# A change to a kernel

A Trainium2 kernel in Tile for eight cores. Each change is traced through the code before it is run; then its result is given, and at the end why.

## The inputs

From the reference program:

~~~python
kernel_name = 'mk_adaln_d1_jaxref_r4_08ee38'
~~~

The reference program's inputs, by name, type and shape, before any split over the cores:

~~~text
L0_attn_x: bfloat16 [4, 1024, 256]
L0_attn_wq: bfloat16 [256, 256]
L0_attn_bq: bfloat16 [256]
L0_attn_wk: bfloat16 [256, 256]
L0_attn_bk: bfloat16 [256]
L0_attn_wv: bfloat16 [256, 256]
L0_attn_bv: bfloat16 [256]
L0_attn_wg: bfloat16 [256, 256]
L0_attn_bg: bfloat16 [256]
L0_attn_wo: bfloat16 [256, 256]
L0_attn_bo: bfloat16 [256]
L0_attn_wd: bfloat16 [16, 256]
L0_attn_bd: bfloat16 [16]
L0_attn_gamma: bfloat16 [256]
L0_attn_beta: bfloat16 [256]
L0_ffn_norm_weight: bfloat16 [256]
L0_ffn_router_w: bfloat16 [8, 256]
L0_ffn_sw1: bfloat16 [256, 1024]
L0_ffn_sb1: bfloat16 [1024]
L0_ffn_sw2: bfloat16 [1024, 256]
L0_ffn_sb2: bfloat16 [256]
L0_ffn_ew1: bfloat16 [8, 256, 1024]
L0_ffn_eb1: bfloat16 [8, 1024]
L0_ffn_ew2: bfloat16 [8, 1024, 256]
L0_ffn_eb2: bfloat16 [8, 256]
L0_c: bfloat16 [4, 256]
L0_wmod: bfloat16 [256, 1536]
~~~

## The kernel

This version passes the check below. Parts that the changes do not touch are left out, as marked.

~~~python
import math
from contextlib import ExitStack, nullcontext
import ml_dtypes
import numpy as np
import concourse.bass as bass
import concourse.tile as tile
from concourse import mybir
from concourse.replica_groups import get_cc_xor_peer_info
from concourse.kernels.custom_comms.mesh import tile_mesh_allgather_device
F32 = mybir.dt.float32
BF = mybir.dt.bfloat16
I32 = mybir.dt.int32
U32 = mybir.dt.uint32
ACTF = mybir.ActivationFunctionType
ALU = mybir.AluOpType
AX = mybir.AxisListType
GROUPS = [list(range(8))]
BATCH = ("core_a", "core_b")
L_MIN = 1e-30
L_MAX = 1e30
ALPHA = 0.95
def input_shard_spec():
    d = {"L0_c": (BATCH, None), "L0_attn_x": (BATCH, None, None)}
    for n in ("wq", "wk", "wv", "wg", "wd"):
        d["L0_attn_" + n] = ("hbm", None)
    for n in ("bq", "bk", "bv", "bg", "bd", "gamma", "beta"):
        d["L0_attn_" + n] = ("hbm",)
    return d
def _tables():
# ... lines 30 to 32 left out
    for g in range(2):
        for j in range(4):
            for d in range(16):
                f = 16 * (4 * g + j)
                pad[f + d, g, 0, j, d] = 1.0
                if d % 2 == 0:
                    pad[f + d + 1, g, 1, j, d] = -1.0
                else:
                    pad[f + d - 1, g, 1, j, d] = 1.0
    kone = np.zeros((128, 1), np.float32)
# ... lines 43 to 55 left out
    small2 = np.concatenate([np.tile(np.arange(64.0), (128, 8)), (p[:, None] < p[None, :])], 1).astype(ml_dtypes.bfloat16)
    dlt = (p[:, None] + 128 * np.arange(7)[None, :]).astype(np.float32)
    dpos4 = 4.0 * np.maximum(p[:, None] - p[None, :], 0)
    f32t = np.concatenate(
        [dlt, (128.0 - p)[:, None], kone, np.tile(np.arange(8.0), (128, 1)), dpos4, np.ones((128, 128)) / 16384.0], 1
# ... lines 61 to 63 left out
class _InOrder:
    def __init__(self, tc, eng):
        self._tc, self._eng, self._last = tc, eng, None
    def __getattr__(self, name):
        fn = getattr(self._eng, name)
        def call(*a, **k):
            if self._last is None:
                self._last = fn(*a, **k)
            else:
                with self._tc.issue_after(self._last.ins):
                    self._last = fn(*a, **k)
            return self._last
        return call
def kernel(tc, ins, outs):
    nc = tc.nc
    g_ = lambda n: ins["L0_" + n]
    out = outs[0]
    V, A, G, T = nc.vector, nc.scalar, nc.gpsimd, nc.tensor
# ... lines 82 to 87 left out
    with (
        tc.tile_pool(name="const", bufs=1) as cp,
        tc.tile_pool(name="wts", bufs=1) as wp,
        tc.tile_pool(name="work", bufs=2) as sp,
        tc.tile_pool(name="psS", bufs=2, space=bass.MemoryType.PSUM) as psS,
        tc.tile_pool(name="psO", bufs=2, space=bass.MemoryType.PSUM) as psO,
        tc.tile_pool(name="psG", bufs=2, space=bass.MemoryType.PSUM) as psG,
        ExitStack() as stack,
    ):
        def gen(name, dtype=F32):
            return psG.tile([128, 512 if dtype == F32 else 1024], dtype, name=name, tag="gen")
        def big(name, dtype=F32):
            return psS.tile([128, 1024 if dtype == F32 else 2048], dtype, name=name, tag="S")
        pid = nc.sync.partition_id()
        par = pid & 1
        attn_scope = tc.tile_pool(name="attn", bufs=1)
        ap = attn_scope.__enter__()
        setup = tc.tile_pool(name="setup", bufs=1)
        up = setup.__enter__()
        xf = g_("attn_x")
        xt = up.tile([128, 8, 256], BF, name="xt")
        small = cp.tile([128, small_np.shape[1]], BF, name="small")
        small2 = cp.tile([128, small2_np.shape[1]], BF, name="small2")
        f32t = cp.tile([128, f32_np.shape[1]], F32, name="f32t")
        ropet = ap.tile([128, 2, 1024], BF, name="ropet")
        wl = [up.tile([128, 256], BF, name=f"wl{i}") for i in range(4)]
        wmodA = up.tile([128, 2, 512], BF, name="wmodA")
        wmodB = ap.tile([128, 2, 1024], BF, name="wmodB")
        cT = up.tile([128, 2], BF, name="cT")
        bqk = up.tile([128, 2], BF, name="bqk")
        wdl = up.tile([8, 256], BF, name="wdl")
        brow = ap.tile([128, 2, 128], BF, name="brow")
        bdr = up.tile([128, 8], BF, name="bdr")
        gbr = ap.tile([128, 2, 128], BF, name="gbr")
        def bcast(ap1d, n):
            return ap1d.unsqueeze(0).to_broadcast([n, ap1d.shape[0]])
        xflat = xf[:, :, :].rearrange("b t e -> (b t) e")
        for i in range(4):
# ... lines 126 to 132 left out
        for i, n in enumerate(("bq", "bk")):
            nc.sync.dma_start(out=bqk[:, i:i + 1], in_=g_("attn_" + n)[:].unsqueeze(1))
        nc.sync.dma_start(out=f32t[:], in_=f32_d[:, :])
        nc.sync.dma_start(out=ropet[:], in_=rope_d[:, :].rearrange("p (s t) -> p s t", s=2))
        nc.sync.dma_start(out=wl[2][:], in_=g_("attn_wv")[:, :])
        nc.sync.dma_start(out=wl[3][:], in_=g_("attn_wg")[:, :])
# ... lines 139 to 142 left out
        nc.sync.dma_start(out=wmodB[:], in_=g_("wmod")[:, 512:1536].rearrange("(k p) n -> p k n", p=128))
        nc.sync.dma_start(out=gbr[:, 0, :], in_=bcast(g_("attn_gamma")[:], 128))
        nc.sync.dma_start(out=gbr[:, 1, :], in_=bcast(g_("attn_beta")[:], 128))
        xo = cp.tile([128, 4, 256], BF, name="xo")
        nc.sync.dma_start(out=xo[:], in_=xflat[bass.ds(par * 512, 512), :].rearrange("(t p) e -> p t e", p=128))
        wol = cp.tile([128, 2, 2, 128], BF, name="wol")
        wo_v = g_("attn_wo")[:, :].rearrange("(t p) e -> p t e", p=128)
        for gg in range(2):
            off = par * 128 if gg == 0 else (1 - par) * 128
            nc.sync.dma_start(out=wol[:, :, gg, :], in_=wo_v[:, :, bass.ds(off, 128)])
        nc.sync.dma_start(out=small2[:], in_=small2_d[:, :])
        rwl = cp.tile([8, 256], BF, name="rwl")
        nc.sync.dma_start(out=rwl[:], in_=g_("ffn_router_w")[:, :])
        b1l = cp.tile([72, 128], BF, name="b1l")
        nc.sync.dma_start(out=b1l[0:64, :], in_=g_("ffn_eb1")[:, :].rearrange("e (j p) -> (e j) p", p=128))
        nc.sync.dma_start(out=b1l[64:72, :], in_=g_("ffn_sb1")[:].rearrange("(j p) -> j p", p=128))
        b2l = cp.tile([9, 256], BF, name="b2l")
        nc.sync.dma_start(out=b2l[0:8, :], in_=g_("ffn_eb2")[:, :])
        nc.sync.dma_start(out=b2l[8:9, :], in_=g_("ffn_sb2")[:].unsqueeze(0))
        nwl = cp.tile([128, 2], BF, name="nwl")
        nc.sync.dma_start(out=nwl[:], in_=g_("ffn_norm_weight")[:].rearrange("(k p) -> p k", p=128))
        nw = cp.tile([128, 2], F32, name="nw")
        bo = cp.tile([128, 256], BF, name="bo")
        nc.sync.dma_start(out=bo[:], in_=bcast(g_("attn_bo")[:], 128))
        w1 = wp.tile([128, 9, 2, 1024], BF, name="w1")
        w2 = wp.tile([128, 9, 8, 256], BF, name="w2")
        for e in [8] + list(range(8)):
            s1 = g_("ffn_sw1")[:, :] if e == 8 else g_("ffn_ew1")[e, :, :]
            s2 = g_("ffn_sw2")[:, :] if e == 8 else g_("ffn_ew2")[e, :, :]
            nc.sync.dma_start(out=w1[:, e, :, :], in_=s1.rearrange("(k p) n -> p k n", p=128))
            nc.sync.dma_start(out=w2[:, e, :, :], in_=s2.rearrange("(k p) n -> p k n", p=128))
# ... lines 174 to 185 left out
        dummy = cp.tile([128, 512], BF, name="dummy")
        V.memset(dummy[:], 0.5)
        cst = cp.tile([128, 8], F32, name="cst")
# ... lines 189 to 191 left out
        kTall = ap.tile([128, 8, 1024], BF, name="kTm")
        kTm = [[kTall[:, 4 * g + j, :] for j in range(4)] for g in range(2)]
        qaug = [ap.tile([128, 8, 4, 32], BF, name=f"qaug{g}") for g in range(2)]
        v1 = ap.tile([128, 8, 8, 17], BF, name="v1")
# ... lines 196 to 202 left out
        def rsqrt_act(dst, src, eps, n, scale=1.0, tag="rs"):
            t = sp.tile([128, n], F32, name=tag, tag=tag)
            A.activation(t[:], src, ACTF.Ln, bias=eps, scale=scale)
            A.activation(dst, t[:], ACTF.Exp, scale=-0.5)
        def sigmoid_act(dst, src, n, tag):
            t = sp.tile([128, n], F32, name=tag, tag=tag)
            V.tensor_scalar(t[:], src, -1.0, 40.0, ALU.mult, ALU.min)
            A.activation(t[:], t[:], ACTF.Exp)
            A.activation(t[:], t[:], ACTF.Ln, bias=ONE)
            A.activation(dst, t[:], ACTF.Exp, scale=-1.0)
        WT = [ap.tile([128, 2, 512], BF, name=f"WT{i}") for i in range(2)]
        def make_WT(i):
            for k in range(2):
                pw = gen("pw")
                T.matmul(pw[:], wl[i][:, 128 * k:128 * k + 128], pad, start=True, stop=True)
                A.activation(WT[i][:, k, :], pw[:], ACTF.Copy)
        xh = up.tile([128, 8, 256], BF, name="xh")
        stt = up.tile([128, 8, 6], F32, name="stt")
        mv = up.tile([128, 8, 2], F32, name="mv")
        rstd = up.tile([128, 8], F32, name="rstd")
        hT = ap.tile([128, 2, 1024], BF, name="hT")
        sg = up.tile([128, 2], F32, name="sg")
        def warm(n, pool=None):
            pd_ = psO.tile([128, 512], F32, name="pwarm", tag="og") if pool is None else big("pwarm")
            for _ in range(n):
                T.matmul(pd_[:, 0:512], dummy[:, 0:128], dummy[:], start=True, stop=True)
        warm(11)
        def fill(n, rhs):
            wtile = psO.tile([128, 512], F32, name="pfill", tag="og")
            for _ in range(n):
                T.matmul(wtile[:, 0:256], dummy[:, 0:128], rhs, start=True, stop=True)
        nmr = up.tile([128, 8], F32, name="nmr")
        scT = up.tile([128, 2], BF, name="scT")
        sac = cp.tile([128, 4], F32, name="sac")
        bcol = cp.tile([128, 4, 2], F32, name="bcol")
        scB = ap.tile([128, 2, 128], BF, name="scB")
        QTall = ap.tile([128, 2, 1024], BF, name="QTall")
        QT = [QTall[:, g, :] for g in range(2)]
        QTa = [ap.tile([128, 1024], BF, name=f"QTa{g}") for g in range(2)]
        ksq = [ap.tile([128, 2], F32, name=f"ksq{g}") for g in range(2)]
        def proj_a(g, i, hf):
            sl = slice(512 * hf, 512 * hf + 512)
            pp = gen("pp0")
            for k in range(2):
                T.matmul(pp[:], WT[i][:, k, 256 * g:256 * g + 128], hT[:, k, sl], start=(k == 0), stop=(k == 1))
            t1 = sp.tile([128, 512], BF, name="t1", tag="t1", bufs=3)
            V.scalar_tensor_tensor(t1[:], pp[:], bcol[:, 2 * g, i:i + 1], ropet[:, 0, sl], ALU.add, ALU.mult)
            return t1
        def proj_b(g, i, hf, t1):
            sl = slice(512 * hf, 512 * hf + 512)
            pp = gen("pp1")
            for k in range(2):
                T.matmul(pp[:], WT[i][:, k, 256 * g + 128:256 * g + 256], hT[:, k, sl], start=(k == 0), stop=(k == 1))
            t2 = sp.tile([128, 512], BF, name="t2", tag="t2", bufs=3)
            V.scalar_tensor_tensor(t2[:], pp[:], bcol[:, 2 * g + 1, i:i + 1], ropet[:, 1, sl], ALU.add, ALU.mult)
            if i == 0:
                V.tensor_tensor(QT[g][:, sl], t1[:], t2[:], ALU.add)
            else:
                k_rows(g, sl, t1, t2)
                junk = sp.tile([128, 512], BF, name="junk", tag="junk", bufs=1)
                V.scalar_tensor_tensor(junk[:], t1[:], 1.0, t1[:], ALU.mult, ALU.mult, accum_out=ksq[g][:, hf:hf + 1])
        def k_rows(g, sl, t1, t2):
            for j in range(4):
                r = slice(32 * j, 32 * j + 32)
                eng = G if j > 0 else V
                eng.tensor_tensor(kTm[g][j][r, sl], t1[r, :], t2[r, :], ALU.add)
        def first_mm(i, hf):
            pb = [big("pp")[:, 0:512], psO.tile([128, 512], F32, name="pp1", tag="og")[:]]
            for r in range(2):
                for k in range(2):
                    T.matmul(pb[r], WT[i][:, k, 128 * r:128 * r + 128], hT[:, k, 512 * hf:512 * hf + 512], start=(k == 0), stop=(k == 1))
            return pb
        def first_t0(i, pb):
            t0 = sp.tile([128, 512], BF, name="t0", tag="t0")
            A.activation(t0[:], pb[0], ACTF.Identity, bias=bcol[:, 0, i:i + 1])
            return t0
        def k_bits(g):
            kb = sp.tile([128, 2, 4], BF, name="kb", tag="kb")
            for hf in range(2):
                V.tensor_scalar(kb[:, hf, :], blk, ksq[g][:, hf:hf + 1], None, ALU.mult)
            return kb
        def first_rope(i, hf, pb, t0, rows=True):
            sl = slice(512 * hf, 512 * hf + 512)
            t1 = sp.tile([128, 512], BF, name="t1", tag="t1", bufs=3)
            t2 = sp.tile([128, 512], BF, name="t2", tag="t2", bufs=3)
            V.scalar_tensor_tensor(t2[:], pb[1], bcol[:, 1, i:i + 1], ropet[:, 1, sl], ALU.add, ALU.mult)
            V.tensor_tensor(t1[:], t0[:], ropet[:, 0, sl], ALU.mult)
            if i == 0:
                V.tensor_tensor(QT[0][:, sl], t1[:], t2[:], ALU.add)
            elif rows:
                k_rows(0, sl, t1, t2)
            return t1, t2
        def first_ksq(hf, t0):
            junk = sp.tile([128, 512], BF, name="junk", tag="junk", bufs=1)
            A.activation(junk[:], t0[:], ACTF.Square, accum_out=ksq[0][:, hf:hf + 1])
        pn2s = [None, None]
        def q_norm_mm(g, q2, kb):
            pn2 = gen("pn2")
            for t in range(8):
                T.matmul(pn2[:, 4 * t:4 * t + 4], q2[:, 128 * t:128 * t + 128], blk, start=(t == 0), stop=True, skip_group_check=True)
            for hf in range(2):
                T.matmul(pn2[:, 32:36], ones_bf, kb[:, hf, :], start=False, stop=(hf == 1), skip_group_check=True)
            return pn2
        def q_norm_fin(g, pn2):
            k2 = sp.tile([128, 4], F32, name="k2", tag="k2")
            V.tensor_copy(k2[:], pn2[:, 32:36])
            pr = sp.tile([128, 8, 4], F32, name="pr", tag="pr")
            V.tensor_tensor(pr[:], pn2[:, 0:32].rearrange("p (t j) -> p t j", j=4), k2[:].unsqueeze(1).to_broadcast([128, 8, 4]), ALU.mult)
            A.activation(pr[:], pr[:], ACTF.Ln, bias=TINY, scale=1.0 / 1024.0)
            A.activation(qaug[g][:, :, :, 16], pr[:], ACTF.Exp, scale=0.5, bias=LNA)
        def q_square(g):
            q2 = sp.tile([128, 1024], BF, name="q2", tag="q2", bufs=1)
            V.tensor_tensor(q2[:], QT[g], QT[g], ALU.mult)
            return q2, k_bits(g)
        def q_shift(g):
            qa = qaug[g]
            pq = gen("pq", BF)
            for t in range(8):
                T.transpose(pq[:, 128 * t:128 * t + 128], qa[:, t, :, :].rearrange("p j c -> p (j c)"), ident)
            for hf in range(2):
                sl = slice(512 * hf, 512 * hf + 512)
                V.tensor_tensor(QTa[g][:, sl], QT[g][:, sl], pq[:, sl], ALU.add)
        hm = up.tile([128, 2], F32, name="hm")
        hmb = up.tile([128, 2, 128], BF, name="hmb")
        z = up.tile([128, 8], F32, name="z")
        pd = up.tile([128, 8], F32, name="pd")
        ld = ap.tile([128, 8], F32, name="ld")
        WvgT = ap.tile([128, 2, 256], BF, name="WvgT")
        wdT = up.tile([128, 2, 8], BF, name="wdT")
        Dh = ap.tile([128, 8, 128], BF, name="Dh")
        def decay_diag(h):
            (V if h == 0 else G).tensor_scalar(Dh[:, h, :], dpos4, ld[:, h:h + 1], None, ALU.mult)
        facl = up.tile([128, 8, 8], F32, name="facl")
        fac = ap.tile([128, 8, 8], F32, name="fac")
        Dq = fac[:, 7, :]
        ld4 = ap.tile([128, 8], F32, name="ld4")
        Vd = ap.tile([128, 28, 8, 17], BF, name="Vd")
        dbase = [0, 7, 13, 18, 22, 25, 27]
        def v_decay(g, d):
            n = 7 - d
            V.tensor_tensor(
                Vd[:, dbase[d]:dbase[d] + n, 4 * g:4 * g + 4, :],
                v1[:, d + 1:8, 4 * g:4 * g + 4, :],
                fac[:, d, 4 * g:4 * g + 4].unsqueeze(2).unsqueeze(1).to_broadcast([128, n, 4, 17]),
                ALU.mult,
            )
        last_mm = [None]
        def scores_of(kx, qx, dx, kt):
            ps = big("ps")
            tail = None
            for hf in range(2):
                diag = kt // 4 == hf
                tail = T.matmul(ps[:, 512 * hf:512 * hf + 512], kx[:, 128 * kt:128 * kt + 128], qx[:, 512 * hf:512 * hf + 512], start=True, stop=not diag, skip_group_check=True)
                if diag:
                    tail = T.matmul(ps[:, 128 * kt:128 * kt + 128], ident, dx, start=False, stop=True, skip_group_check=True)
            last_mm[0] = tail
            return ps
        def scores(h, kt):
            g, j = h // 4, h % 4
            return scores_of(kTm[g][j], QTa[g][:], Dh[:, h, :], kt)
        def aggr(t):
            V.bn_aggr(mv[:, t, :], stt[:, t, :])
        def x_hat(t):
            if t == 1:
                A.activation(xh[:, t, :], xt[:, t, :], ACTF.Identity, scale=rstd[:, t:t + 1], bias=nmr[:, t:t + 1])
            else:
                V.tensor_scalar(xh[:, t, :], xt[:, t, :], mv[:, t, 0:1], rstd[:, t:t + 1], ALU.subtract, ALU.mult)
        def w_mm(i):
            pws = [gen("pw"), gen("pw")]
            for k in range(2):
                T.matmul(pws[k][:], wl[i][:, 128 * k:128 * k + 128], pad, start=True, stop=True)
            return pws
        def w_out(i, k, pws):
            A.activation(WT[i][:, k, :], pws[k][:], ACTF.Copy)
        def flip(hf):
            px = [big("pxa", BF), psO.tile([128, 1024], BF, name="pxb", tag="og")]
            for t in range(4):
                for k in range(2):
                    T.transpose(px[k][:, 128 * t:128 * t + 128], xh[:, 4 * hf + t, 128 * k:128 * k + 128], ident)
            return px
        def h_in(hf, px, k):
            dst, src = hT[:, k, 512 * hf:512 * hf + 512], px[k][:, 0:512]
            if k == 0:
                A.activation(dst, src, ACTF.Identity, scale=sac[:, 2 + k:3 + k], bias=sac[:, k:k + 1])
            else:
                V.tensor_scalar(dst, src, sac[:, 2 + k:3 + k], sac[:, k:k + 1], ALU.mult, ALU.add)
        def v_mm(hf):
            pvv = gen("pvv") if hf == 0 else psO.tile([128, 512], F32, name="pvv1", tag="og")
            T.matmul(pvv[:].rearrange("p (t n) -> p t n", t=4), ones_bf[0:1, :], brow[0:1, 0, :].unsqueeze(1).to_broadcast([1, 4, 128]), start=True, stop=False, skip_group_check=True)
            for t4 in range(4):
                for k in range(2):
                    T.matmul(pvv[:, 128 * t4:128 * t4 + 128], hT[:, k, 512 * hf + 128 * t4:512 * hf + 128 * t4 + 128], WvgT[:, k, 0:128], start=False, stop=(k == 1), skip_group_check=True)
            return pvv
        def v_out(hf, pvv):
            dst, src = v1[:, 4 * hf:4 * hf + 4, :, 0:16], pvv[:].rearrange("p (t h c) -> p t h c", t=4, c=16)
            if hf == 0:
                A.activation(dst, src, ACTF.Copy)
            else:
                V.tensor_copy(dst, src)
        V, A, T = _InOrder(tc, nc.vector), _InOrder(tc, nc.scalar), _InOrder(tc, nc.tensor)
# ... lines 403 to 410 left out
        V.tensor_tensor(scT[:], cT[:], sg[:], ALU.mult)
        G.tensor_copy(scB[:], scT[:].unsqueeze(2).to_broadcast([128, 2, 128]))
        V.scalar_tensor_tensor(nmr[:, 0:4], mv[:, 0:4, 0], -1.0, rstd[:, 0:4], ALU.mult, ALU.mult)
        x_hat(1)
# ... lines 415 to 419 left out
        V.bn_stats(stt[:, 6, :], xt[:, 6, :])
        pm = gen("pm")
        for ch in range(4):
            for k in range(2):
# ... lines 424 to 435 left out
        w_out(0, 1, pws)
        V.tensor_copy(bcol[:].rearrange("p a b -> p (a b)"), pm[:, 8:16])
        for g in range(2):
            V.tensor_tensor(bcol[:, 2 * g, 1:2], bcol[:, 2 * g, 1:2], kone, ALU.add)
        for t in (4, 5, 6, 7):
            x_hat(t)
# ... lines 442 to 448 left out
        tq0 = first_t0(0, pq0)
        pv = gen("pv", BF)
        for k in range(2):
            for i in range(2):
# ... lines 453 to 457 left out
        pq1 = first_mm(0, 1)
        pz = gen("pz")
        for k in range(2):
            for t in range(8):
# ... lines 462 to 464 left out
        V.tensor_tensor(hm[:], hm[:], sac[:, 0:2], ALU.add)
        V.tensor_copy(hmb[:], hm[:].unsqueeze(2).to_broadcast([128, 2, 128]))
        tq1 = first_t0(0, pq1)
        pk0 = first_mm(1, 0)
        first_rope(0, 1, pq1, tq1)
        q2s = sp.tile([128, 1024], BF, name="q2", tag="q2", bufs=1)
# ... lines 471 to 479 left out
        sgz = sp.tile([128, 8], F32, name="sgz", tag="sgz")
        V.tensor_scalar(sgz[:], z[:], -1.0, 40.0, ALU.mult, ALU.min)
        k_rows(0, slice(0, 512), *t12)
        first_ksq(1, tk1)
        A.activation(sgz[:], sgz[:], ACTF.Exp)
# ... lines 485 to 494 left out
        A.activation(ld[:], pd[:], ACTF.Ln, scale=-1.0, bias=ONE)
        k_rows(0, slice(512, 1024), *t12)
        v_out(0, pvv0)
        pvv1 = v_mm(1)
        decay_diag(0)
        V.tensor_tensor(facl[:, 0:7, :], ld[:].unsqueeze(1).to_broadcast([128, 7, 8]), dlt.unsqueeze(2).to_broadcast([128, 7, 8]), ALU.mult)
        V.tensor_scalar(facl[:, 7, :], ld[:], d128, None, ALU.mult)
        V.tensor_scalar(ld4[:], ld[:], 4.0, None, ALU.mult)
        A.activation(fac[:], facl[:], ACTF.Exp)
        q_shift(0)
        sq_ = [scores(0, 0), scores(0, 1)]
        v_out(1, pvv1)
        for d in range(7):
            v_decay(0, d)
        V, A, T = nc.vector, nc.scalar, nc.tensor
        decay_diag(1)
        bc = cp.tile([128, 1024], F32, name="bc")
        gabo = cp.tile([128, 256], F32, name="gabo")
        def mod_rows(ch):
            pr = gen("pmr")
            for k in range(2):
                T.matmul(pr[:], scB[:, k, :], wmodB[:, k, 512 * ch:512 * ch + 512], start=(k == 0), stop=(k == 1))
            V.tensor_copy(bc[:, 512 * ch:512 * ch + 512], pr[:])
        def mod_floor():
            G.tensor_scalar(bc[:, 512:768], bc[:, 512:768], 1.0, None, ALU.add)
            for c0 in (0, 768):
                sgn = sp.tile([128, 256], F32, name="sgn", tag="sgn", bufs=1)
# ... lines 522 to 529 left out
            for q in range(2):
                G.tensor_tensor(w2[:, 8, 4 * q:4 * q + 4, :], w2[:, 8, 4 * q:4 * q + 4, :], bc[:, 768:1024].unsqueeze(1).to_broadcast([128, 4, 256]), ALU.mult)
        setup.__exit__(None, None, None)
        ptp = stack.enter_context(tc.tile_pool(name="pt", bufs=3, reuse_waits="tile"))
        slp = ptp
        krow = ptp.tile([128, 1024], F32, name="krow", bufs=1)
        nc.sync.dma_start(out=krow[:], in_=krow_d[:, :])
        gt = ap.tile([128, 8, 128], BF, name="gt")
        gz = ap.tile([128, 8, 128], BF, name="gz")
        ge = ap.tile([128, 8, 128], F32, name="ge")
        def g_half(hf):
            pg = gen("pgt")
            for t4 in range(4):
                for k in range(2):
                    T.matmul(pg[:, 128 * t4:128 * t4 + 128], hT[:, k, 512 * hf + 128 * t4:512 * hf + 128 * t4 + 128], WvgT[:, k, 128:256], start=(k == 0), stop=(k == 1), skip_group_check=True)
            V.tensor_tensor(gz[:, 4 * hf:4 * hf + 4, :], pg[:].rearrange("p (t c) -> p t c", t=4), brow[:, 1, :].unsqueeze(1).to_broadcast([128, 4, 128]), ALU.add)
            e = ge[:, 4 * hf:4 * hf + 4, :]
            V.tensor_scalar(e, gz[:, 4 * hf:4 * hf + 4, :], -1.0, 40.0, ALU.mult, ALU.min)
        def g_exp():
            A.activation(ge[:], ge[:], ACTF.Exp)
        def g_add():
            V.tensor_scalar(ge[:], ge[:], 1.0, None, ALU.add)
        def g_rec(t):
            V.reciprocal(ge[:, t, :], ge[:, t, :])
        gb = ap.tile([128, 8, 128], BF, name="gb")
        def g_mul():
            G.tensor_tensor(gz[:], gz[:], ge[:], ALU.mult)
        def g_mul2():
            V.tensor_tensor(gt[:], gz[:], gbr[:, 0, :].unsqueeze(1).to_broadcast([128, 8, 128]), ALU.mult)
            G.tensor_tensor(gb[:], gz[:], gbr[:, 1, :].unsqueeze(1).to_broadcast([128, 8, 128]), ALU.mult)
        woT = cp.tile([128, 2, 256], BF, name="woT")
        rwT = cp.tile([128, 2, 8], BF, name="rwT")
        b1c = cp.tile([128, 72], F32, name="b1c")
        xb = cp.tile([128, 4, 256], F32, name="xb")
        def consts_a():
            pwo = gen("pwo", BF)
            for gg in range(2):
                for mo in range(2):
                    T.transpose(pwo[:, 256 * gg + 128 * mo:256 * gg + 128 * mo + 128], wol[:, mo, gg, :], ident)
                T.transpose(pwo[:, 512 + 8 * gg:520 + 8 * gg], rwl[:, 128 * gg:128 * gg + 128], ident[0:8, 0:8])
            for gg in range(2):
                V.tensor_tensor(woT[:, gg, :], pwo[:, 256 * gg:256 * gg + 256], bc[:, 0:256], ALU.mult)
            V.tensor_copy(rwT[:].rearrange("p k n -> p (k n)"), pwo[:, 512:528])
        def consts_b():
            pb1 = gen("pb1", BF)
            T.transpose(pb1[:, 0:72], b1l[:], ident[0:72, 0:72])
            V.tensor_copy(b1c[:], pb1[:, 0:72])
            V.tensor_copy(nw[:], nwl[:])
            for t in range(4):
                G.tensor_tensor(xb[:, t, :], xo[:, t, :], gabo[:], ALU.add)
        pay = ap.tile([128, 8, 128], BF, name="pay")
        rcv = cp.tile([128, 2, 4, 128], BF, name="rcv")
        lG = ap.tile([128, 8, 8], F32, name="lG")
        lS = ap.tile([128, 8], F32, name="lS")
        def expo(ps):
            P = ptp.tile([128, 1024], BF, name="P", tag="P")
            A.activation(P[:], ps[:], ACTF.Exp, scale=0.25)
            return P
        def new_og():
            return psO.tile([128, 2, 8, 17], F32, name="og", tag="og")
        def weigh_of(vpast, vfut, kt, P, og):
            for qt in range(8):
                rhs, f = (vpast(qt), 0) if qt >= kt else (vfut(qt), 1)
                T.matmul(og[:, f, qt, :], P[:, 128 * qt:128 * qt + 128], rhs, start=(kt == 0 and qt == 0), stop=(kt == 7), skip_group_check=True)
        def weigh(h, kt, P, og):
            weigh_of(lambda q: v1[:, kt, h, :], lambda q: Vd[:, dbase[kt - q - 1] + q, h, :], kt, P, og)
        def finish_a(og, Dcol, l_out):
            o = sp.tile([128, 8, 17], F32, name="o", tag="o")
# ... lines 598 to 600 left out
            rl = sp.tile([128, 8], F32, name="rl", tag="rl")
            V.reciprocal(rl[:], l_out)
            on = sp.tile([128, 8, 16], F32, name="on", tag="on", bufs=6)
            sq = sp.tile([128, 8, 16], F32, name="sq", tag="sq")
            s2 = sp.tile([128, 2], F32, name="s2", tag="s2", bufs=3)
            V.scalar_tensor_tensor(on[:], o[:, :, 0:16], 1.0, rl[:].unsqueeze(2).to_broadcast([128, 8, 16]), ALU.mult, ALU.mult, accum_out=s2[:, 0:1])
            V.scalar_tensor_tensor(sq[:], on[:], 1.0, on[:], ALU.mult, ALU.mult, accum_out=s2[:, 1:2])
            return on, s2
        def finish_s(on, s2):
            pg = gen("pg")
            T.matmul(pg[:, 0:2], onesN, s2[:], start=True, stop=True)
            mg = sp.tile([128, 2], F32, name="mg", tag="mg", bufs=6)
            V.tensor_copy(mg[:], pg[:, 0:2])
            vr = sp.tile([128, 1], F32, name="vr", tag="vr", bufs=6)
            V.scalar_tensor_tensor(vr[:], mg[:, 0:1], mg[:, 0:1], mg[:, 1:2], ALU.mult, ALU.subtract)
            V.tensor_scalar(vr[:], vr[:], 0.0, -1.0, ALU.min, ALU.mult)
            return on, mg, vr
        def finish_b(cols, on, mg, vr):
            rg = sp.tile([128, 1], F32, name="rg", tag="rg")
            rsqrt_act(rg[:], vr[:], EPS5, 1, tag="rs2")
            V.scalar_tensor_tensor(on[:], on[:], mg[:, 0:1], gt[:, :, cols], ALU.subtract, ALU.mult)
            V.scalar_tensor_tensor(pay[:, :, cols], on[:], rg[:, 0:1], gb[:, :, cols], ALU.mult, ALU.add)
        def head_cols(h):
            return slice(16 * h, 16 * h + 16)
        def guard():
            lf = lG[:].rearrange("p j t -> p (j t)")
            ok = sp.tile([128, 64], F32, name="ok", tag="ok", bufs=1)
            okc = sp.tile([128, 1], F32, name="okc", tag="okc", bufs=1)
            V.tensor_scalar(ok[:], lf, L_MIN, None, ALU.is_ge)
            V.scalar_tensor_tensor(ok[:], lf, L_MAX, ok[:], ALU.is_le, ALU.mult, accum_out=okc[:])
            badb = sp.tile([128, 1], BF, name="badb", tag="badb", bufs=1)
            V.tensor_scalar(badb[:], okc[:], -1.0, 64.0, ALU.mult, ALU.add)
            pf = gen("pf")
            T.matmul(pf[0:1, 0:1], badb[:], ones_bf[:, 0:1], start=True, stop=True)
            fl = sp.tile([1, 1], I32, name="fl", tag="fl")
            V.tensor_copy(fl[:], pf[0:1, 0:1])
            return fl
        def redo(fl):
            fv = nc.values_load(fl[0:1, 0:1], min_val=0, max_val=8192)
            with tc.If(fv > 0):
                with tc.For_i(0, 8) as hv:
                    kc = slp.tile([128, 1024], BF, name="kc", tag="kc", bufs=1)
                    V.tensor_copy(kc[:], kTall[:, bass.ds(hv, 1), :].rearrange("p o n -> p (o n)"))
                    qc = slp.tile([128, 1024], BF, name="qc", tag="qc", bufs=1)
                    V.tensor_copy(qc[:], QTall[:, bass.ds(hv // 4, 1), :].rearrange("p o n -> p (o n)"))
                    sc1 = sp.tile([128, 2], F32, name="sc1", tag="sc1", bufs=1)
                    V.tensor_copy(sc1[:, 0:1], ld4[:, bass.ds(hv, 1)])
                    V.tensor_copy(sc1[:, 1:2], fac[:, 7, bass.ds(hv, 1)])
                    dc = slp.tile([128, 128], BF, name="dc", tag="dc", bufs=1)
                    V.tensor_copy(dc[:], Dh[:, bass.ds(hv, 1), :].rearrange("p o n -> p (o n)"))
                    vc = slp.tile([128, 8, 17], BF, name="vc", tag="vc", bufs=1)
                    V.tensor_copy(vc[:], v1[:, :, bass.ds(hv, 1), :].rearrange("p t o c -> p t (o c)"))
                    vdc = slp.tile([128, 28, 17], BF, name="vdc", tag="vdc", bufs=1)
                    V.tensor_copy(vdc[:], Vd[:, :, bass.ds(hv, 1), :].rearrange("p t o c -> p t (o c)"))
                    dmx = sp.tile([128, 8], F32, name="dmx", tag="dmx", bufs=1)
                    for qt in range(8):
                        ps = big("ps")
                        for hf in range(2):
                            T.matmul(ps[:, 512 * hf:512 * hf + 512], qc[:, 128 * qt:128 * qt + 128], kc[:, 512 * hf:512 * hf + 512], start=True, stop=True)
                        sc = ge[:].rearrange("p t c -> p (t c)")
                        V.tensor_scalar(sc, krow[:], -128.0 * qt, 0.0, ALU.add, ALU.max)
                        V.scalar_tensor_tensor(sc, sc, sc1[:, 0:1], ps[:], ALU.mult, ALU.add)
                        V.tensor_reduce(dmx[:, qt:qt + 1], sc, AX.X, ALU.max)
                    qa = qaug[0]
                    V.tensor_copy(qa[:, :, :, 16], dmx[:].unsqueeze(2).to_broadcast([128, 8, 4]))
                    pq = gen("pq", BF)
                    for t in range(8):
                        T.transpose(pq[:, 128 * t:128 * t + 128], qa[:, t, :, :].rearrange("p j c -> p (j c)"), ident)
                    qs = slp.tile([128, 1024], BF, name="qs", tag="qs", bufs=1)
                    V.tensor_tensor(qs[:], qc[:], pq[:], ALU.add)
                    og = gen("ogs")[:, 0:272].rearrange("p (f t c) -> p f t c", f=2, c=17)
                    for kt in range(8):
                        P = expo(scores_of(kc[:], qs[:], dc[:], kt))
                        weigh_of(lambda q: vc[:, kt, :], lambda q: vdc[:, dbase[kt - q - 1] + q, :], kt, P, og)
                    finish_b(bass.ds(hv * 16, 16), *finish_s(*finish_a(og, sc1[:, 1:2], lS[:])))
        def exchange():
            with tc.collective(replica_groups=GROUPS, shared_outs=[rcv[:]], sems=1, alternate_barrier_sems=True) as cc:
                (recv,) = cc.sems
                for arm in tc.SwitchCoreId([mybir.EngineType.Pool], n=128):
                    p = arm.logical % 2
                    peer = get_cc_xor_peer_info(arm.logical, 1, node_id_4=arm.node_id_4)
                    cc.remote_dma(rcv[:, 1], pay[:, 4 - 4 * p:8 - 4 * p, :], remote_sem=recv, pid=peer.peer_pid, routing_id=peer.peer_routing_id, dma_engine_mask=peer.peer_dma_mask)
                    cc.remote_dma(rcv[:, 0], pay[:, 4 * p:4 * p + 4, :], remote_sem=recv, pid=arm.pa.pnc, routing_id=arm.pa.rid, dma_engine_mask=peer.peer_dma_mask)
                cc.wait_inc(recv, 32, acquire=[rcv[:]])
        vd = [lambda d=d: v_decay(1, d) for d in range(7)]
        box = {}
        def pj(i, hf):
            def first():
                box["t1"] = proj_a(1, i, hf)
            def second():
                proj_b(1, i, hf, box["t1"])
            return first, second
        def q_sq():
            box["q"] = q_square(1)
        def q_mm():
            q_norm_fin(1, q_norm_mm(1, *box["q"]))
        idle = lambda: None
        def decay_some(lo, hi):
            for h in range(lo, hi):
                decay_diag(h)
        def g_rec2(t):
            g_rec(t)
            g_rec(t + 1)
        bg = [lambda: decay_some(2, 4)]
        heads = [f for i, hf in ((1, 0), (1, 1), (0, 0), (0, 1)) for f in pj(i, hf)]
        for k, f in enumerate(heads):
            bg.append(f)
            if k < 7:
                bg.append(vd[k])
        bg += [q_sq, q_mm, idle, lambda: q_shift(1)]
        bg += [lambda: decay_some(4, 8), lambda: mod_rows(0), lambda: mod_rows(1), mod_floor, lambda: g_half(0), idle, lambda: g_half(1), g_exp, g_add]
        bg += [lambda t=t: g_rec2(t) for t in range(0, 8, 2)]
        bg += [g_mul, consts_a, idle, g_mul2, consts_b, idle, idle]
        its = [(h, kt) for h in range(8) for kt in range(8)]
        og, fin = None, None
        late = []
        for n, (h, kt) in enumerate(its):
            P = expo(sq_.pop(0))
            if n + 2 < len(its):
                sq_.append(scores(*its[n + 2]))
            if kt == 0:
                og = new_og()
            weigh(h, kt, P, og)
            if kt == 1 and fin is not None:
                mid = finish_a(fin[1], Dq[:, fin[0]:fin[0] + 1], lG[:, fin[0], :])
            elif bg:
                with tc.issue_after(last_mm[0].ins) if n + 2 < len(its) else nullcontext():
                    bg.pop(0)()
            elif late and kt != 0:
                finish_b(*late.pop(0))
            if kt == 3 and fin is not None:
                late.append((head_cols(fin[0]), *finish_s(*mid)))
            if kt == 7:
                fin = (h, og)
# ... lines 735 to 745 left out
        fp = stack.enter_context(tc.tile_pool(name="ffn", bufs=2, reuse_waits="tile"))
        x2 = fp.tile([128, 4, 256], F32, name="x2", bufs=1)
        comb = cp.tile([128, 4, 9], F32, name="comb")
        over = cp.tile([128, 4, 8], F32, name="over")
        V.memset(comb[:, :, 8:9], 1.0)
        gbB = bc[:, 768:1024]
        HC = [dict(), dict()]
        def og1(name, dtype=F32):
            return psO.tile([128, 512 if dtype == F32 else 1024], dtype, name=name, tag="og")
        def pre_a(c):
            pt = gen("pt", BF)
            aT = fp.tile([128, 2, 2, 128], BF, name="aT", tag="aT")
            for tt in range(2):
                for gg in range(2):
                    T.transpose(pt[:, 256 * tt + 128 * gg:256 * tt + 128 * gg + 128], rcv[:, gg, 2 * c + tt, :], ident)
            A.activation(aT[:].rearrange("p t k n -> p (t k n)"), pt[:, 0:512], ACTF.Copy)
            po = og1("po")
            for tt in range(2):
                for gg in range(2):
                    T.matmul(po[:, 256 * tt:256 * tt + 256], aT[:, tt, gg, :], woT[:, gg, :], start=(gg == 0), stop=(gg == 1), skip_group_check=True)
            V.tensor_tensor(x2[:, 2 * c:2 * c + 2, :], po[:].rearrange("p (t n) -> p t n", t=2), xb[:, 2 * c:2 * c + 2, :], ALU.add)
        def pre_b(c):
            D = HC[c]
            mv2 = sp.tile([128, 2, 2], F32, name="mv2", tag="mv2")
            for tt in range(2):
                s6 = sp.tile([128, 6], F32, name="s6", tag="s6")
                V.bn_stats(s6[:], x2[:, 2 * c + tt, :])
                V.bn_aggr(mv2[:, tt, :], s6[:])
            r2 = sp.tile([128, 2], F32, name="r2", tag="r2")
            rsqrt_act(r2[:], mv2[:, :, 1], EPS5, 2, tag="rs3")
            h2 = fp.tile([128, 2, 256], F32, name="h2", tag="h2")
            hs = fp.tile([128, 256], F32, name="hs", tag="hs")
            ss = sp.tile([128, 2], F32, name="ss", tag="ss")
# ... lines 779 to 783 left out
            r3 = sp.tile([128, 2], F32, name="r3", tag="r3")
            rsqrt_act(r3[:], ss[:], EPS8, 2, scale=1.0 / 256.0, tag="rs4")
            nb = fp.tile([128, 2, 256], BF, name="nb", tag="nb")
# ... lines 787 to 791 left out
            nT = fp.tile([128, 2, 256], BF, name="nT", tag="nT")
# ... lines 793 to 796 left out
        def logits(c):
            if not pl_box:
                pl_box.append(og1("pl"))
            nT = HC[c]["nT"]
            for tt in range(2):
                t = 2 * c + tt
                for k in range(2):
                    T.matmul(pl_box[0][:, 8 * t:8 * t + 8], nT[:, k, 128 * tt:128 * tt + 128], rwT[:, k, :], start=(t == 0 and k == 0), stop=(k == 1), skip_group_check=True)
        S = fp.tile([128, 4, 8, 64], BF, name="S", bufs=1)
        combb = fp.tile([128, 4, 9], BF, name="combb", bufs=1)
        def route():
            pr = sp.tile([128, 4, 8], F32, name="prb", tag="prb")
            sigmoid_act(pr[:].rearrange("p t e -> p (t e)"), pl_box[0][:, 0:32], 32, "sgr")
            v8 = sp.tile([128, 4, 8], F32, name="v8", tag="v8")
            ix = sp.tile([128, 4, 8], U32, name="ix", tag="ix")
# ... lines 812 to 815 left out
            ixf = sp.tile([128, 4, 2], F32, name="ixf", tag="ixf")
            V.tensor_copy(ixf[:], ix[:, :, 0:2])
            io = iota8.unsqueeze(1).to_broadcast([128, 4, 8])
            eq = sp.tile([128, 2, 4, 8], F32, name="eq", tag="eq")
            for s in range(2):
                V.tensor_tensor(eq[:, s], io, ixf[:, :, s:s + 1].to_broadcast([128, 4, 8]), ALU.is_equal)
            sel = sp.tile([128, 4, 8], BF, name="sel", tag="sel")
            V.tensor_tensor(sel[:], eq[:, 0], eq[:, 1], ALU.add)
            pp = og1("pos")
            for t in range(4):
                T.matmul(pp[:, 8 * t:8 * t + 8], tri, sel[:, t, :], start=(t == 0), stop=True, skip_group_check=True)
            posm = sp.tile([128, 4, 8], F32, name="posm", tag="posm")
            V.scalar_tensor_tensor(posm[:], pp[:, 0:32].rearrange("p (t e) -> p t e", e=8), 1.0, sel[:], ALU.add, ALU.mult)
            V.tensor_scalar(posm[:], posm[:], -1.0, None, ALU.add)
            for t in range(4):
                V.tensor_tensor(S[:, t], iota64, posm[:, t, :].unsqueeze(2).to_broadcast([128, 8, 64]), ALU.is_equal)
            den = sp.tile([128, 4, 1], F32, name="den", tag="den")
            V.scalar_tensor_tensor(den[:], v8[:, :, 0:1], 1e-6, v8[:, :, 1:2], ALU.add, ALU.add)
            V.reciprocal(den[:], den[:])
            w12 = sp.tile([128, 4, 2], F32, name="w12", tag="w12")
            V.tensor_tensor(w12[:], v8[:, :, 0:2], den[:].to_broadcast([128, 4, 2]), ALU.mult)
            for s in range(2):
                V.tensor_tensor(eq[:, s], eq[:, s], w12[:, :, s:s + 1].to_broadcast([128, 4, 8]), ALU.mult)
            V.tensor_tensor(comb[:, :, 0:8], eq[:, 0], eq[:, 1], ALU.add)
            V.tensor_copy(combb[:], comb[:])
            V.scalar_tensor_tensor(over[:], posm[:], 63.5, comb[:, :, 0:8], ALU.is_ge, ALU.mult)
        xg = fp.tile([128, 2, 8, 256], BF, name="xg", bufs=1)
        def gather(p2):
# ... lines 844 to 849 left out
            for k in range(2):
                src = pg[:, 512 * k:512 * k + 512]
                dst = xg[:, k, 2 * p2:2 * p2 + 2, :].rearrange("p e c -> p (e c)")
                if k == 0:
                    A.activation(dst, src, ACTF.Copy, scale=nw[:, 0:1])
                else:
                    V.tensor_scalar(dst, src, nw[:, 1:2], None, ALU.mult)
        CT = fp.tile([128, 2, 8, 128], BF, name="CT", bufs=1)
        wsl = fp.tile([128, 2, 8], F32, name="wsl", bufs=1)
        cbT = fp.tile([9, 512], BF, name="cbT", bufs=1)
        def scatter_mats():
# ... lines 861 to 870 left out
            for c in range(2):
# ... lines 872 to 875 left out
                for q in range(2):
                    eng_dst, eng_src = CT[:, c, 4 * q:4 * q + 4, :], pc[:, 512 * q:512 * q + 512].rearrange("p (e n) -> p e n", e=4)
                    if q == 0:
                        A.activation(eng_dst, eng_src, ACTF.Copy)
                    else:
                        V.tensor_copy(eng_dst, eng_src)
        def relu(dst, src, b, on_act):
            if on_act:
                A.activation(dst, src, ACTF.Relu, bias=b)
            else:
                V.tensor_scalar(dst, src, b, 0.0, ALU.add, ALU.max)
        def hidden(w1e, b1e, rhs, act=(0, 2, 4, 5, 6)):
            hh = fp.tile([128, 8, 256], BF, name="hh", tag="hh", bufs=4)
            for q in range(2):
                ph = big("ph")
                for j4 in range(4):
                    jj = q * 4 + j4
                    for k in range(2):
                        T.matmul(ph[:, 256 * j4:256 * j4 + 256], w1e[:, k, 128 * jj:128 * jj + 128], rhs(k), start=(k == 0), stop=(k == 1), skip_group_check=True)
                for j4 in range(4):
                    relu(hh[:, q * 4 + j4, :], ph[:, 256 * j4:256 * j4 + 256], b1e[:, q * 4 + j4:q * 4 + j4 + 1], q * 4 + j4 in act)
            return hh
        acc = []
        def shared(c):
            hh = hidden(w1[:, 8, :, :], b1c[:, 64:72], lambda k: HC[c]["nT"][:, k, :], (0, 1, 2, 4, 5, 6) if c == 0 else tuple(range(8)))
            if c == 0:
                acc.extend(gen(f"acc{tt}")[:].rearrange("p (c n) -> p c n", c=2) for tt in range(2))
            for tt in range(2):
                for jj in range(8):
                    T.matmul(acc[tt][:, c, :], hh[:, jj, 128 * tt:128 * tt + 128], w2[:, 8, jj, :], start=(c == 0 and jj == 0), stop=False, skip_group_check=True)
        def bias2():
            for c in range(2):
                for tt in range(2):
                    T.matmul(acc[tt][:, c, :], cbT[:, 256 * c + 128 * tt:256 * c + 128 * tt + 128], b2l[:], start=False, stop=False, skip_group_check=True)
        def hid_e(e):
            return hidden(w1[:, e, :, :], b1c[:, 8 * e:8 * e + 8], lambda k: xg[:, k, e, :])
        def out_half(e, hg, c, py, y, last):
            for jj in range(8):
                T.matmul(py[:, 256 * c:256 * c + 256], hg[:, jj, 128 * c:128 * c + 128], w2[:, e, jj, :], start=(jj == 0 and (c == 0 or last)), stop=(jj == 7), skip_group_check=True)
            V.scalar_tensor_tensor(y[:, c, :], py[:, 256 * c:256 * c + 256], wsl[:, c, e:e + 1], gbB, ALU.mult, ALU.mult)
        def new_y():
            return fp.tile([128, 2, 256], BF, name="y", tag="y", bufs=4)
        def out_e(e, hg):
            py = og1("py")
            y = new_y()
            for c in range(2):
                for jj in range(8):
                    T.matmul(py[:, 256 * c:256 * c + 256], hg[:, jj, 128 * c:128 * c + 128], w2[:, e, jj, :], start=(c == 0 and jj == 0), stop=(jj == 7), skip_group_check=True)
            for c in range(2):
                V.scalar_tensor_tensor(y[:, c, :], py[:, 256 * c:256 * c + 256], wsl[:, c, e:e + 1], gbB, ALU.mult, ALU.mult)
            return y
        def combine_half(e, y, c):
            for tt in range(2):
                r = slice(64 * tt, 64 * tt + 64)
                T.matmul(acc[tt][:, c, :], CT[r, c, e, :], y[r, c, :], start=False, stop=(e == 7), skip_group_check=True)
        def combine(e, y):
            for c in range(2):
                combine_half(e, y, c)
        def overflow_flag():
            ov = sp.tile([128, 1], F32, name="ov", tag="ov")
            ob2 = sp.tile([128, 32], F32, name="ob2", tag="ob2")
            V.tensor_scalar(ob2[:], over[:].rearrange("p t e -> p (t e)"), 0.0, None, ALU.is_gt)
            V.tensor_reduce(ov[:], ob2[:], AX.X, ALU.add)
            ovb = sp.tile([128, 1], BF, name="ovb", tag="ovb")
            V.tensor_copy(ovb[:], ov[:])
            pf = og1("pf2")
            T.matmul(pf[0:1, 0:1], ovb[:], ones_bf[:, 0:1], start=True, stop=True)
            f2 = sp.tile([1, 1], I32, name="f2", tag="f2")
            V.tensor_copy(f2[:], pf[0:1, 0:1])
            return f2
        def overflow(f2):
            fv2 = nc.values_load(f2[0:1, 0:1], min_val=0, max_val=4096)
            with tc.If(fv2 > 0):
                with tc.For_i(0, 8) as ev_:
                    b1x = sp.tile([128, 8], F32, name="b1x", tag="b1x", bufs=1)
                    ovx = sp.tile([128, 4], F32, name="ovx", tag="ovx", bufs=1)
                    V.tensor_copy(b1x[:], b1c[:, bass.ds(ev_ * 8, 8)])
                    V.tensor_copy(ovx[:], over[:, :, bass.ds(ev_, 1)].rearrange("p t o -> p (t o)"))
                    for c in range(2):
                        hh = hidden(w1[:, bass.ds(ev_, 1), :, :].rearrange("p o k n -> p (o k) n"), b1x[:], lambda k: HC[c]["nT"][:, k, :])
                        w2e = w2[:, bass.ds(ev_, 1), :, :].rearrange("p o k n -> p (o k) n")
                        for tt in range(2):
# ... lines 958 to 960 left out
                            tmp = fp.tile([128, 256], F32, name="hs", tag="hs")
# ... lines 962 to 964 left out
        evs = [fp.tile([128, 8, 512], BF, name=f"ev{c}", bufs=1) for c in range(2)]
        for c in range(2):
            G.memset(evs[c][:], 0.0)
        def send_half(cc, c):
            ob = fp.tile([128, 2, 256], BF, name="ob", tag="ob")
# ... lines 970 to 973 left out
            for arm in tc.SwitchCoreId([mybir.EngineType.Pool], n=128):
                r = arm.logical % 8
                peer = get_cc_xor_peer_info(arm.logical, max(r, 1), node_id_4=arm.node_id_4)
                pid_, rid_ = (peer.peer_pid, peer.peer_routing_id) if r else (arm.pa.pnc, arm.pa.rid)
                cc.remote_dma(ev[:, r, :], src, remote_sem=recv, pid=pid_, routing_id=rid_, dma_engine_mask=peer.peer_dma_mask)
                if r == 0:
# ... lines 980 to 1027 left out
~~~

## The check

Each version is built for the chip and then run in the instruction-level simulator with its race detector on. The run must end, and the outputs must be finite and agree with the reference within bounds. A version can fail by a data race, a semaphore race, a deadlock, NaN or inf, wrong values, a read of memory that it has not written, or a refusal by the build. The simulator fills memory that was never written with NaN and refuses most reads of bytes that still belong to an earlier tile. Tile gives a tile its slot at its first write; tiles of one tag take their slots in the order in which the code first writes them, while other ready work may be reordered; a deadlock over slots is found when the kernel is built.

## Change 1, to the kernel above

~~~diff
--- before.py
+++ after.py
@@ -240,19 +240,14 @@
         QT = [QTall[:, g, :] for g in range(2)]
         QTa = [ap.tile([128, 1024], BF, name=f"QTa{g}") for g in range(2)]
         ksq = [ap.tile([128, 2], F32, name=f"ksq{g}") for g in range(2)]
-        def proj_a(g, i, hf):
+        def proj_mm(g, i, hf, r, k, pp):
+            T.matmul(pp[:], WT[i][:, k, 256 * g + 128 * r:256 * g + 128 * r + 128], hT[:, k, 512 * hf:512 * hf + 512], start=(k == 0), stop=(k == 1))
+        def proj_a(g, i, hf, pp):
+            t1 = sp.tile([128, 512], BF, name="t1", tag="t1", bufs=3)
+            V.scalar_tensor_tensor(t1[:], pp[:], bcol[:, 2 * g, i:i + 1], ropet[:, 0, 512 * hf:512 * hf + 512], ALU.add, ALU.mult)
+            return t1
+        def proj_b(g, i, hf, pp, t1):
             sl = slice(512 * hf, 512 * hf + 512)
-            pp = gen("pp0")
-            for k in range(2):
-                T.matmul(pp[:], WT[i][:, k, 256 * g:256 * g + 128], hT[:, k, sl], start=(k == 0), stop=(k == 1))
-            t1 = sp.tile([128, 512], BF, name="t1", tag="t1", bufs=3)
-            V.scalar_tensor_tensor(t1[:], pp[:], bcol[:, 2 * g, i:i + 1], ropet[:, 0, sl], ALU.add, ALU.mult)
-            return t1
-        def proj_b(g, i, hf, t1):
-            sl = slice(512 * hf, 512 * hf + 512)
-            pp = gen("pp1")
-            for k in range(2):
-                T.matmul(pp[:], WT[i][:, k, 256 * g + 128:256 * g + 256], hT[:, k, sl], start=(k == 0), stop=(k == 1))
             t2 = sp.tile([128, 512], BF, name="t2", tag="t2", bufs=3)
             V.scalar_tensor_tensor(t2[:], pp[:], bcol[:, 2 * g + 1, i:i + 1], ropet[:, 1, sl], ALU.add, ALU.mult)
             if i == 0:
@@ -553,10 +548,10 @@
             V.reciprocal(ge[:, t, :], ge[:, t, :])
         gb = ap.tile([128, 8, 128], BF, name="gb")
         def g_mul():
-            G.tensor_tensor(gz[:], gz[:], ge[:], ALU.mult)
+            V.tensor_tensor(gz[:], gz[:], ge[:], ALU.mult)
         def g_mul2():
             V.tensor_tensor(gt[:], gz[:], gbr[:, 0, :].unsqueeze(1).to_broadcast([128, 8, 128]), ALU.mult)
-            G.tensor_tensor(gb[:], gz[:], gbr[:, 1, :].unsqueeze(1).to_broadcast([128, 8, 128]), ALU.mult)
+            V.tensor_tensor(gb[:], gz[:], gbr[:, 1, :].unsqueeze(1).to_broadcast([128, 8, 128]), ALU.mult)
         woT = cp.tile([128, 2, 256], BF, name="woT")
         rwT = cp.tile([128, 2, 8], BF, name="rwT")
         b1c = cp.tile([128, 72], F32, name="b1c")
@@ -685,11 +680,16 @@
         vd = [lambda d=d: v_decay(1, d) for d in range(7)]
         box = {}
         def pj(i, hf):
-            def first():
-                box["t1"] = proj_a(1, i, hf)
-            def second():
-                proj_b(1, i, hf, box["t1"])
-            return first, second
+            def unit(r, k):
+                if k == 0:
+                    box["pp"] = gen("pp0")
+                proj_mm(1, i, hf, r, k, box["pp"])
+                if k == 1:
+                    if r == 0:
+                        box["t1"] = proj_a(1, i, hf, box["pp"])
+                    else:
+                        proj_b(1, i, hf, box["pp"], box["t1"])
+            return [lambda r=r, k=k: unit(r, k) for r in range(2) for k in range(2)]
         def q_sq():
             box["q"] = q_square(1)
         def q_mm():
@@ -705,9 +705,10 @@
         heads = [f for i, hf in ((1, 0), (1, 1), (0, 0), (0, 1)) for f in pj(i, hf)]
         for k, f in enumerate(heads):
             bg.append(f)
-            if k < 7:
-                bg.append(vd[k])
-        bg += [q_sq, q_mm, idle, lambda: q_shift(1)]
+            if k % 4 == 3:
+                bg.append(vd[k // 4])
+        bg += vd[4:6]
+        bg += [q_sq, vd[6], q_mm, idle, lambda: q_shift(1)]
         bg += [lambda: decay_some(4, 8), lambda: mod_rows(0), lambda: mod_rows(1), mod_floor, lambda: g_half(0), idle, lambda: g_half(1), g_exp, g_add]
         bg += [lambda t=t: g_rec2(t) for t in range(0, 8, 2)]
         bg += [g_mul, consts_a, idle, g_mul2, consts_b, idle, idle]
~~~

### Trace

**Step 1, the hunks.**
- Hunk 1 splits the projection. `proj_mm` issues one matmul for (g, i, hf, r, k) into a passed `pp`. `proj_a` and `proj_b` keep only the Vector and GpSimd work (tags "t1", "t2", "junk").
- Hunk 2 moves `g_mul` and the `gb` half of `g_mul2` from `G` to `V` (buffers `gz`, `ge`, `gb`, `gbr`).
- Hunk 3 makes `pj` return four units instead of two closures. `box["pp"]` carries a "gen" PSUM tile between two units.
- Hunk 4 reorders `bg`: one `vd` after each four units, then `vd[4:6]`, `q_sq`, `vd[6]`, `q_mm`, `idle`, `q_shift(1)`.

**Step 2, shapes in hunk 1.** For r=0 the weight slice is `256*g : 256*g+128`, and for r=1 it is `256*g+128 : 256*g+256`, as in the removed lines. The moving slice `512*hf : 512*hf+512` equals the old `sl`. `ropet[:, 0, ...]` and `ropet[:, 1, sl]` are unchanged, and `proj_b` still defines `sl` for `QT` and `k_rows`. The output is 512 fp32, which is 2 KiB, one bank. The operands match the old ones.

**Step 3, an accumulation left open over an iteration.** Unit k=0 writes `pp` with `start=True`, and unit k=1 adds with `start=False` in a later trip. Could something clear or displace the bank between? The lambdas bind `r=r, k=k`, and a call of `pj` has its own `i, hf`. Units run in the order (0,0), (0,1), (1,0), (1,1), and `vd` entries fall only after a fourth unit, so `box["pp"]` is always the tile from the unit before. Between two units come `scores` (pool psS), `weigh` (pool psO) and, at kt == 3, `finish_s`, which takes `gen("pg")`. The "gen" tag has two slots: `pp` holds one and `pg` the other, and `pg` is drained by its own `V.tensor_copy(mg[:], pg[:, 0:2])`. The Trainium skill's PSUM page says that `first_mm` clears bits only in the bank being written, so another bank's `start` leaves `pp` alone. `t1` has three slots and one live tile. No circular wait appears here.

**Step 4, hunk 2.** `V.tensor_tensor(gz, gz, ge)` has SBUF operands on 128 partitions, all starting in quadrant 0. `gb` is now written by V and read in `finish_b` by V through tracked tiles. Element-for-element in-place output on `gz` reads each element before replacing it. Both instructions are legal on Vector. This hunk closes.

**Step 5, positions in the old `bg`.** Index 0 is `decay_some(2, 4)`. Eight heads and seven `vd` take indices 1 to 15. `q_sq` is 16, `q_mm` 17, `idle` 18, `q_shift(1)` 19, `decay_some(4, 8)` 20.

Pops happen in each trip n unless `kt == 1 and fin is not None`. `fin` is None at n=1, so n=1 pops. It is set at n=7, so n=9, 17, 25, 33 and so on do not pop. Hence indices 0–8 pop at n=0–8, 9–15 at n=10–16, 16–22 at n=18–24, 23–29 at n=26–32. The old `q_shift(1)` ran at n=21, and `decay_some(4, 8)` at n=22.

**Step 6, positions in the new `bg`.**
- index 0: `decay_some(2, 4)`
- 1–4: units of (1,0); 5: `vd[0]`
- 6–9: units of (1,1); 10: `vd[1]`
- 11–14: units of (0,0); 15: `vd[2]`
- 16–19: units of (0,1); 20: `vd[3]`
- 21, 22: `vd[4]`, `vd[5]`
- 23: `q_sq`; 24: `vd[6]`; 25: `q_mm`; 26: `idle`; 27: `q_shift(1)`
- 28: `decay_some(4, 8)`

By the pop map, index 22 falls at n=24, 23 at n=26, 24 at n=27, 25 at n=28, 26 at n=29, 27 at n=30 and 28 at n=31.

**Step 7, the first reader of group 1.** Is n=30 early enough? The loop runs `P = expo(sq_.pop(0))`, then `sq_.append(scores(*its[n + 2]))`, then `weigh`, and only after those `bg.pop(0)()`. At n=30, `its[32]` is (4, 0). `scores(4, 0)` has g=1 and j=0, and returns `scores_of(kTm[1][0], QTa[1][:], Dh[:, 4, :], 0)`. Its first matmul reads `qx[:, 0:512]`, which is `QTa[1][:, 0:512]`.

The only printed writer of `QTa[1]` is `q_shift(1)`: `V.tensor_tensor(QTa[g][:, sl], QT[g][:, sl], pq[:, sl], ALU.add)`. It is traced later in the same trip n=30. The read thus precedes its writer in program order by one pop.

Does automatic dependency tracking repair this? No: an access is ordered after earlier writes of its tile. A later write becomes a write after a read, so `q_shift(1)` waits for the matmul. Moreover `issue_after(last_mm[0].ins)` adds an edge from the last of those score matmuls to the TensorE transposes that `q_shift` traces. Scheduling therefore cannot pull the write in front of the read.

**Step 8, a second read of the same kind.** `scores(4, 0)` with hf=0 has `diag` true and reads `Dh[:, 4, :]`. `decay_some(4, 8)`, its writer, is index 28 at n=31. At n=31 `scores(4, 1)` is also traced before the pop and reads that slice again. `decay_diag(0)`, `decay_diag(1)` and `decay_some(2, 4)` fill only heads 0 to 3, so this part of `Dh` is also unwritten.

**Step 9, the other deadlines.** `kTm[1]` is complete at index 9, n=10, in time. `Vd` for group 1 is complete with `vd[6]` at n=27, ahead of `weigh(4, 1)` at n=33. The list has 48 entries and ends at n=53. `on` with `bufs=6` gets its seventh tile at n=57, after `late` has popped at n=54 and 55, so the delayed drain does not block that tag.

**Step 10, unseen lines.** Lines 735 to 745 follow `fin = (h, og)` and are left out, and so are 196–202 and 403–410. Nothing printed there shows another writer of `QTa[1]` or a second pop of `bg`. The passing version had `q_shift(1)` done by n=21, so it needed neither.

**Step 11, weighing.** The split projection, the PSUM slots and the engine moves hold. The longer background list pushes `q_shift(1)` to n=30, behind the score matmul that needs it, and `decay_some(4, 8)` to n=31. Both are fixed by trace order, so they hold on every schedule. The first thing met should be TensorE's read of `QTa[1]` with no bytes written. NaN in the scores would be its consequence, and a builder complaint over a tile read before its first write is a lesser possibility. The forecast is a read of unwritten memory.

Verdict before the run: it reads memory that it has not written, or goes out of bounds (chance of passing: 4 in 100).

### Result

The version read memory that it had not written, or went out of bounds.

~~~text
concourse.bass_interp.WorkerFailure: Worker process crashed during simulation: 1 (exit code 1), 2 (exit code 1), 3 (exit code 1), 4 (exit code 1), 5 (exit code 1), 6 (exit code 1), 7 (exit code 1), 8 (exit code 1)
Worker 1 raised RuntimeError: Attempt to read data for sbuf tensor QTa1_250 (id: 54) accessed memory that's uninitialized
(The other workers' errors are in this exception's `raised`, and on stderr.)
~~~

## Trying a fix

Step 7 found this fault: `QTa1_250` (id 54) is the `QTa[1]` read at n=30. Step 8's unwritten `Dh` slice is the same slip. Both writers must pop by n=29, index 26; moving `vd` entries later supplies that and keeps the split projection.

~~~diff
--- before.py
+++ after.py
@@ -708,7 +708,6 @@
             if k % 4 == 3:
                 bg.append(vd[k // 4])
-        bg += vd[4:6]
-        bg += [q_sq, vd[6], q_mm, idle, lambda: q_shift(1)]
-        bg += [lambda: decay_some(4, 8), lambda: mod_rows(0), lambda: mod_rows(1), mod_floor, lambda: g_half(0), idle, lambda: g_half(1), g_exp, g_add]
+        bg += [q_sq, vd[4], q_mm, vd[5], lambda: q_shift(1)]
+        bg += [lambda: decay_some(4, 8), vd[6], lambda: mod_rows(0), lambda: mod_rows(1), mod_floor, lambda: g_half(0), idle, lambda: g_half(1), g_exp, g_add]
         bg += [lambda t=t: g_rec2(t) for t in range(0, 8, 2)]
         bg += [g_mul, consts_a, idle, g_mul2, consts_b, idle, idle]
~~~

`q_shift(1)` is index 25 at n=28 and `decay_some(4, 8)` index 26 at n=29, both before `scores(4, 0)` at n=30. `vd[6]` pops at n=30, well before its first reader at n=39. The list has 47 entries and ends at n=52, so `late` still drains before the seventh `on` at n=57. The remaining risk is a hidden fault in the split PSUM groups or the engine moves; neither shows one. Chance of passing: 90 in 100.

The patched version passed the check.

The run confirms the new order in the simulator; it was not run on a chip. The patch cures the fault and keeps the split units, giving up the empty trip `idle` between `q_mm` and `q_shift(1)`. The engine moves passed with the rest, not alone. "`late` still drains" says too much: only three of its six entries leave by n=55, at n=53, 54 and 55, which is enough for the seventh `on`.

## Why change 1 failed

The deciding rule is that Tile's dependencies follow trace order: a write traced after a read can only wait for that read, never supply it. The order comes from the loop body, where the look-ahead `scores(*its[n + 2])` stands before `bg.pop(0)()`. Before the change the shorter list traced both producers at n=21 and n=22, well ahead of n=30.

A chip would be harmed too: by the code, the matmul takes bytes that nothing has written, so head 4's scores for its first key tile would be arbitrary. Whether `guard` would catch that on a chip was not run.

The trace in hindsight. Step 7, resting on the recount in steps 5 and 6, decided it, and that recount holds. The result settles the lesser doubt in step 11: the build accepted the early read and the simulator refused it. Step 10 leaned on left-out lines for the absence of another writer; the message bears that out for the time before the read.

The second fault, `Dh[:, 4, :]` read at n=30 and 31 before `decay_some(4, 8)` at n=31, was masked by the first and was not run alone. The patched version does not have it, since that entry moves to n=29.

To carry over. When background work in a software-pipelined loop is split into more queue entries or put in another order, recompute the trip at which each producer is popped, counting the trips that pop nothing, and compare it with the trip that traces its first reader, including any look-ahead such as `its[n + 2]`.
